# A change to a kernel

A Trainium2 kernel in raw Bass. Each change is traced through the code before it is run; then its result is given, and at the end why.

## The inputs

From the reference program:

~~~python
kernel_name = 'mk_early_fusion_d2_tok_img768_r4_1d703c'
~~~

The reference program's inputs, by name, type and shape:

~~~text
x: float32 [32, 3, 128, 128]
txt: float32 [32, 32, 192]
L0_tok_weight: float32 [192, 3, 16, 16]
L0_tok_move_bias: float32 [3]
L0_attn_Wq: float32 [192, 192]
L0_attn_bq: float32 [192]
L0_attn_Wk: float32 [192, 192]
L0_attn_bk: float32 [192]
L0_attn_Wv: float32 [192, 192]
L0_attn_bv: float32 [192]
L0_attn_Wo: float32 [192, 192]
L0_attn_bo: float32 [192]
L0_ffn_slots: float32 [64, 192]
L0_ffn_scale: float32 [64]
L0_ffn_fc1_weight: float32 [64, 192, 768]
L0_ffn_fc1_bias: float32 [64, 768]
L0_ffn_fc2_weight: float32 [64, 768, 192]
L0_ffn_fc2_bias: float32 [64, 192]
L0_ffn_norm_weight: float32 [192]
L1_attn_Wq: float32 [192, 192]
L1_attn_Wk: float32 [192, 192]
L1_attn_Wv: float32 [192, 192]
L1_ffn_Wr: float32 [192, 8]
L1_ffn_W1: float32 [8, 192, 768]
L1_ffn_b1: float32 [8, 768]
L1_ffn_W2: float32 [8, 768, 192]
L1_ffn_b2: float32 [8, 192]
~~~

## The kernel

This version passes the check below. Parts that the changes do not touch are left out, as marked.

~~~python
from contextlib import ExitStack
import itertools
import numpy as np
import concourse.bass as bass
from concourse import mybir
F32 = mybir.dt.float32
BF16 = mybir.dt.bfloat16
F32R = mybir.dt.float32r
ALU = mybir.AluOpType
ACT = mybir.ActivationFunctionType
AX = mybir.AxisListType
B = 32
T_IMG, T_TXT = 64, 32
T = T_IMG + T_TXT
D = 192
HALF = D // 2
# ... lines 17 to 19 left out
NH, DH = 12, 16
HH = NH // 2
HPAD = 32
HG = 128 // HPAD
NG = NH // HG
TB = T // HPAD
def head_at(r, s):
    return HH * (s // 2) + 2 * r + s % 2
# ... lines 28 to 50 left out
UNROLL = 4
def item(eng, sem, b, per=1):
    eng.wait_ge(sem, b * per + per)
def reused(eng, sem, b, depth, per=1):
    if not isinstance(b, int) or b >= depth:
        eng.wait_ge(sem, b * per - (depth - 1) * per)
def steps(eng, n, stages, unroll=UNROLL, depth=UNROLL):
    last = max(lag for _, lag in stages)
    first = -(-(last + depth) // unroll) * unroll
    for t in range(first):
        for stage, lag in stages:
            if t >= lag:
                stage(t - lag, (t - lag) % unroll)
    end = n // unroll
    with eng.Fori(first // unroll, end) as j:
        for u in range(unroll):
            for stage, lag in stages:
                stage(j * unroll + (u - lag), (u - lag) % unroll)
    for t in range(end * unroll, n + last):
        for stage, lag in stages:
            if t - lag < n:
                stage(t - lag, (t - lag) % unroll)
def few_steps(n, stages, unroll=2):
    for t in range(n + max(lag for _, lag in stages)):
        for stage, lag in stages:
            if 0 <= t - lag < n:
                stage(t - lag, (t - lag) % unroll)
# ... lines 78 to 89 left out
def build(nc, A):
    with ExitStack() as ctx:
        g = Prog(nc)
        def sem(name):
            return ctx.enter_context(nc.semaphore(name))
# ... lines 95 to 100 left out
        g.s_const = sem("s_const")
        g.stats = sb("stats", [T, B, 6])
        g.rstd = sb("rstd", [T, B])
        g.nmr = sb("nmr", [T, B])
# ... lines 105 to 112 left out
        g.s_e, g.s_hi, g.s_lo, g.s_top, g.s_b1r = (sem(n) for n in ("s_e", "s_hi", "s_lo", "s_top", "s_b1r"))
        g.s_x = [sem(f"s_x{i}") for i in range(NX)]
        g.s_add = sem("s_add")
        g.s_ring = [sem(f"s_ring{i}") for i in range(NU)]
        psum = ctx.enter_context(nc.psum_tensor("psum", [128, 8, 512], F32))
        g.ps = psum
        with ExitStack() as lists:
            def small(name, shape):
                return lists.enter_context(nc.sbuf_tensor(name, shape, F32))
            with ExitStack() as layer0:
# ... lines 123 to 126 left out
                g.slT = small0("slT", [HALF, 2, NS])
                with ExitStack() as weights:
                    def weight(name, shape):
                        return weights.enter_context(nc.sbuf_tensor("a_" + name, shape, F32))
                    g.a0 = dict(wqk=weight("wqk", [HALF + 1, 2, 2 * D]), wv=weight("wv", [HALF + 1, 2, D]),
                                wo=weight("wo", [128, 2, D]), bo=weight("bo", [T, D]), hmask=weight("hmask", [HALF, 2]),
# ... lines 133 to 149 left out
def layernorm_scale(eng_v, eng_s, g, s):
    st = g.stats
    mean, half_diff, var, sq = (g.lnt[:, i, :] for i in range(4))
    if eng_v is not None:
        v = eng_v
        v.tensor_tensor(mean, st[:, :, 1], st[:, :, 4], ALU.add).then_inc(s, 1)
        v.tensor_tensor(half_diff, st[:, :, 1], st[:, :, 4], ALU.subtract).then_inc(s, 1)
# ... lines 157 to 163 left out
        v.reciprocal(g.rstd[:, :], sq).then_inc(s, 1)
        v.wait_ge(s, 8)
        v.scalar_tensor_tensor(g.nmr[:, :], mean, -0.5, g.rstd[:, :], ALU.mult, ALU.mult).then_inc(s, 1)
# ... lines 167 to 170 left out
def expert_weights(nc, g, held):
# ... lines 172 to 175 left out
    full = {n: g.flat[:, at:at + size[n]] for n, at in zip(names, itertools.accumulate(size.values(), initial=0))}
# ... lines 177 to 193 left out
def load_attention0(sp, A, g):
    w = g.a0
    sp.dma_start(w["sl"][:, :], A["slots"]).then_inc(g.s_slw, 16)
    sp.dma_start(w["sl_scale"][:, :], A["slot_scale"].unsqueeze(1)).then_inc(g.s_slw, 16)
    sp.dma_start(g.nw[:, :], A["norm_w"].unsqueeze(0).broadcast_to([T, D])).then_inc(g.s_slw, 16)
    sp.dma_start(w["wqk"][0:HALF, :, :], A["a0_wqk"][0:D, :].rearrange("(k p) n -> p k n", k=2)).then_inc(g.s_w0, 16)
    sp.dma_start(w["wqk"][HALF:HALF + 1, 1, :], A["a0_wqk"][D:D + 1, :]).then_inc(g.s_w0, 16)
    sp.dma_start(w["wv"][0:HALF, :, :], A["a0_wv"][0:D, :].rearrange("(k p) n -> p k n", k=2)).then_inc(g.s_w0, 16)
    sp.dma_start(w["wv"][HALF:HALF + 1, 1, :], A["a0_wv"][D:D + 1, :]).then_inc(g.s_w0, 16)
    sp.dma_start(w["wo"][:, :, :], A["a0_wo"].rearrange("(c p) n -> p c n", c=2)).then_inc(g.s_w0, 16)
    sp.dma_start(w["bo"][:, :], A["a0_bo"].unsqueeze(0).broadcast_to([T, D])).then_inc(g.s_w0, 16)
    sp.dma_start(w["hmask"][:, :], A["head_mask"]).then_inc(g.s_w0, 16)
def embed(nc, A, g):
# ... lines 207 to 212 left out
    with ExitStack() as ctx:
        def sem(name):
            return g.phase_sem(name)
# ... lines 216 to 225 left out
        s_w, s_txt = sem("e_w"), sem("e_txt")
        s_x = [sem(f"e_x{c}") for c in range(NCH)]
        s_ones, s_wsign, s_wabs, s_sfps, s_sf = (sem(n) for n in ("e_ones", "e_wsign", "e_wabs", "e_sfps", "e_sf"))
        s_sign, s_row, s_edge, s_tile, s_out, s_stats, s_ln = (
            sem(n) for n in ("e_sign", "e_row", "e_edge", "e_tile", "e_out", "e_stats", "e_ln"))
# ... lines 231 to 246 left out
        def _(pool):
            pool.memset(ones[:, :], 1.0 / KP).then_inc(s_ones, 1)
            pool.wait_ge(s_w, 48)
            for c in range(NCH):
# ... lines 251 to 255 left out
                pool.tensor_tensor(tok, tok, keep[:, :].unsqueeze(2).broadcast_to([128, KC, CH // 8]),
# ... lines 257 to 270 left out
        def _(pe):
# ... lines 272 to 277 left out
            with pe.Fori(0, NCH) as c:
                item(pe, s_edge, c)
                for u in range(TPC):
                    pe.wait_ge(s_out, c * (2 * TPC) + 2 * (u + 1))
                    for k in range(KC):
                        mm = pe.matmul(g.ps[:, u, 0:D], x_sign[:, k, bass.ds(c * CH + u * 128, 128)],
# ... lines 284 to 286 left out
        def _(v):
# ... lines 288 to 291 left out
            def scale_tiles(c):
                for u in range(TPC):
                    v.wait_ge(s_tile, c * TPC + u + 1)
                    for i in range(2):
                        b = c * (2 * TPC) + 2 * u + i
                        v.tensor_tensor(g.h[0:T_IMG, bass.ds(b, 1), :],
                                        g.ps[64 * i:64 * i + 64, u, 0:D].unsqueeze(1),
                                        sf[64 * i:64 * i + 64, :].unsqueeze(1), ALU.mult).then_inc(s_out, 1)
            v.wait_ge(s_txt, 16)
            with v.Fori(0, NCH) as c:
                scale_tiles(c)
                v.wait_ge(s_out, c * SPC + (SPC + 2 * TPC))
                for i in range(SPC):
                    v.bn_stats(g.stats[:, bass.ds(c * SPC + i, 1), :].rearrange("p a s -> p (a s)"),
                               g.h[:, bass.ds(c * SPC + i, 1), :].rearrange("p a d -> p (a d)")).then_inc(s_stats, 1)
            v.wait_ge(s_stats, B)
            layernorm_scale(v, None, g, s_ln)
def attention0(nc, A, g):
    with ExitStack() as ctx:
        def sem(name):
            return g.phase_sem("a_" + name)
        def sb(name, shape, dt=F32):
            return ctx.enter_context(nc.sbuf_tensor("a_" + name, shape, dt))
        wqk, wv, wo, bo, hmask, sl, sl_scale = (
            g.a0[n] for n in ("wqk", "wv", "wo", "bo", "hmask", "sl", "sl_scale"))
        xn = sb("xn", [T, 2, D])
        xT = sb("xT", [HALF + 1, 2, 2, T])
        qT = sb("qT", [HALF, 2, 2, T])
        kT = sb("kT", [HALF, 2, 2, 2, T])
        vv = sb("vv", [T, 4, NH, HPAD])
        p = sb("p", [T, 2, NH, T])
        pT = sb("pT", [T, NG, HG, T])
        oT = sb("oT", [128, 2, T])
        turned = sb("turned", [128, NG, TB, HPAD])
        recip = sb("recip", [128, NG, TB])
        packed = sb("packed", [128, TB, HG, DH])
        sl_junk = sb("sl_junk", [NS, D])
        sl_n = sb("sl_n", [NS, 4])
# ... lines 330 to 344 stand in the diff
        bank_pT = [g.ps[0:T, 6 + r % 2, 0:HG * T] for r in range(NG)]
        block = ctx.enter_context(nc.Block())
        @block.sync
        def _(sp):
            for u in range(NU):
                load_unit(sp, A, g, u)
        @block.gpsimd
        def _(pool):
            pool.memset(vv[:, :, :, :], 1.0).then_inc(s_vset, 1)
# ... lines 354 to 364 stand in the diff
            act.activation(sl_junk[:, :], sl[:, :], ACT.Square, accum_out=sl_n[:, 0:1]).then_inc(s_sl, 1)
            act.wait_ge(s_sl, 1)
            act.activation(sl_n[:, 1:2], sl_n[:, 0:1], ACT.Sqrt).then_inc(s_slroot, 1)
            act.wait_ge(s_vset, 1)
            act.wait_ge(s_w, 7 * 16)
            def x_copy(b, i):
                item(act, s_xTp, b)
# ... lines 372 to 384 stand in the diff
                act.activation(vv[:, i, :, 0:DH],
                               bank_x[0:T, 2 * T:2 * T + D].rearrange("p (h d) -> p h d", d=DH), ACT.Copy).then_inc(s_vs, 1)
# ... lines 387 to 411 stand in the diff
                hb = g.h[:, bass.ds(b, 1), :]
                v.tensor_tensor(hb, bank_out.unsqueeze(1), hb, ALU.add).then_inc(s_res, 1)
                v.wait_ge(s_res, b + 1)
                v.bn_stats(g.stats[:, bass.ds(b, 1), :].rearrange("p a s -> p (a s)"),
                           hb.rearrange("p a d -> p (a d)")).then_inc(s_st, 1)
            def maximum(b, i):
                item(v, s_sc, b)
                v.tensor_reduce(mx[:, i % 2, :].rearrange("p (r h) -> p r h", r=NG), scores, AX.X, ALU.max).then_inc(s_mx, 1)
            def subtract(b, i):
                item(v, s_mx, b)
                reused(v, s_pTp, b, 2, NG)
                v.tensor_tensor(p[:, i % 2, :, :].rearrange("p (r h) t -> p r h t", r=NG), scores,
                                mx[:, i % 2, :].rearrange("p (r h) -> p r h", r=NG).unsqueeze(3).broadcast_to([T, NG, HG, T]),
                                ALU.subtract).then_inc(s_sub, 1)
            def divide(b, i):
                item(v, s_oTp, b)
                reused(v, s_op, b, 1)
                v.transpose(turned[:, :, :, :].rearrange("p r n lane -> p (r n lane)"),
                            bank_oT.rearrange("p r t -> p (r t)")).then_inc(s_sum, 1)
                v.wait_ge(s_sum, 3 * b + 1)
                v.reciprocal(recip[:, :, :], turned[:, :, :, DH]).then_inc(s_sum, 1)
                v.wait_ge(s_sum, 3 * b + 2)
                v.tensor_tensor(packed[:, :, 0:NG, :], turned[:, :, :, 0:DH].rearrange("p r n d -> p n r d"),
                                recip[:, :, :].rearrange("p r n -> p n r").unsqueeze(3).broadcast_to([128, TB, NG, DH]),
                                ALU.mult).then_inc(s_sum, 1)
                v.wait_ge(s_sum, 3 * b + 3)
                v.transpose(oT[:, :, :].rearrange("p c (n lane) -> p n c lane", lane=HPAD),
                            packed[:, :, :, :].rearrange("p n (c r) d -> p n c (r d)", c=2)).then_inc(s_oTs, 1)
            v.memset(packed[:, :, NG, :], 0.0)
            v.wait_ge(s_slroot, 1)
            v.tensor_scalar(sl_n[:, 2:3], sl_n[:, 1:2], EPS, None, ALU.max).then_inc(s_sl, 1)
            v.wait_ge(s_sl, 2)
            v.reciprocal(sl_n[:, 3:4], sl_n[:, 2:3]).then_inc(s_sl, 1)
            v.wait_ge(s_sl, 3)
# ... lines 446 to 452 stand in the diff
        def _(pe):
            pe.wait_ge(g.s_const, 16)
            pe.wait_ge(s_sl, 4)
            for k in range(2):
                mm = pe.transpose(slT_ps[:, k, :], sl[:, k * HALF:(k + 1) * HALF], g.ident[0:NS, 0:NS])
            mm.then_inc(s_slT, 1)
            pe.wait_ge(s_w, 7 * 16)
            pe.wait_ge(s_set, 1)
# ... lines 461 to 485 stand in the diff
                        rows = slice(HPAD * r, HPAD * r + HPAD)
                        mm = pe.matmul(g.ps[0:T, 3 + r, 2 * hf * T:2 * (hf + 1) * T], qT[rows, i % 2, hf, :],
                                       kT[rows, i % 2, hf, :, :].rearrange("p a t -> p (a t)"), start=True, stop=True,
                                       tile_position=(HPAD * r, 0))
                mm.then_inc(s_sc, 1)
            def turn(b, i, r):
# ... lines 492 to 523 stand in the diff
            return ctx.enter_context(nc.sbuf_tensor("m_" + name, shape, dt))
        g.yT = sb("yT", [128, KQ, SH, B])
        g.combT = sb("combT", [128, B, T])
        dispatch(nc, A, g)
        g.y2 = sb("y2", [128, B, D])
        slot_ffn(nc, A, g)
        combine(nc, A, g)
def dispatch(nc, A, g):
    NP = B // 2
    CH = 4
    NQ = B // CH
    with ExitStack() as ctx:
        def sem(name):
            return g.phase_sem("d_" + name)
        def sb(name, shape, dt=F32):
            return ctx.enter_context(nc.sbuf_tensor("d_" + name, shape, dt))
        u = sb("u", [T, B, D])
        junk = sb("junk", [T, D])
        xT = sb("xT", [HALF, 2, 2, 2, T])
        lg = sb("lg", [T, B, NS])
        dm = sb("dm", [NS, 2, CH, T])
        dT = sb("dT", [T, 2, CH, NS])
        cs = sb("cs", [T, 2, 3, CH])
        dsm = sb("dsm", [NS, 2, 3, CH])
        neg_mean = sb("neg_mean", [T, B])
        in_scale = sb("in_scale", [T, B])
        lg_scale = sb("lg_scale", [T, B])
        ss = sb("ss", [T, B])
        root = sb("root", [T, 2, B])
        t_ms = sb("t_ms", [T, B])
        (s_neg, s_u, s_sq, s_xTp, s_xTs, s_raw, s_ms, s_root, s_chain, s_scales, s_lg, s_lgT, s_cmx, s_csub, s_cexp,
         s_csum, s_crs, s_c, s_dmx, s_dsub, s_dexp, s_dsum, s_drs, s_d, s_dTp, s_cTp, s_dTs, s_cTs, s_yp, s_ys) = (
             sem(n) for n in ("neg", "u", "sq", "xTp", "xTs", "raw", "ms", "root", "chain", "scales", "lg", "lgT",
                              "cmx", "csub", "cexp", "csum", "crs", "c", "dmx", "dsub", "dexp", "dsum", "drs", "d",
                              "dTp", "cTp", "dTs", "cTs", "yp", "ys"))
        b_x = [g.ps[0:HALF, i, 0:4 * T].rearrange("p (b k t) -> p b k t", b=2, k=2) for i in range(2)]
        raw = g.ps[0:T, 4:8, :].rearrange("p n (b s) -> p (n b) s", s=NS)
        b_lgT = g.ps[0:NS, 0, 0:CH * T].rearrange("p (b t) -> p b t", b=CH)
# ... lines 562 to 565 left out
        def wide(small, n):
            return small.unsqueeze(2).broadcast_to([small.shape[0], small.shape[1], n])
# ... lines 568 to 570 left out
        def _(v):
            v.tensor_scalar(neg_mean[:, :], g.lnt[:, 0, :], -0.5, None, ALU.mult).then_inc(s_neg, 1)
            v.tensor_tensor(t_ms[:, :], g.rstd[:, :], g.rstd[:, :], ALU.mult).then_inc(s_chain, 1)
# ... lines 574 to 576 left out
            with v.Fori(0, B // UNROLL) as j:
                for i in range(UNROLL):
                    b = j * UNROLL + i
                    v.scalar_tensor_tensor(u[:, bass.ds(b, 1), :], g.h[:, bass.ds(b, 1), :], neg_mean[:, bass.ds(b, 1)],
                                           g.nw[:, :].unsqueeze(1), ALU.add, ALU.mult).then_inc(s_u, 1)
# ... lines 582 to 584 left out
            v.tensor_tensor(in_scale[:, :], in_scale[:, :], g.rstd[:, :], ALU.mult).then_inc(s_chain, 1)
# ... lines 586 to 602 left out
            def dispatch_max(q, i):
# ... lines 604 to 607 left out
                v.tensor_tensor(dm[:, i, :, :], b_lgT, wide(dsm[:, i, 0, :], T), ALU.subtract).then_inc(s_dsub, 1)
# ... lines 609 to 624 left out
            few_steps(NQ, [(dispatch_max, 1), (logits, 0), (scale_turned, 2), (dispatch_sum, 1), (combine_sum, 1)])
        @block.gpsimd
        def _(pool):
            def combine_sub(q, i):
                item(pool, s_cmx, q)
                item(pool, s_lgT, q)
                pool.tensor_tensor(lg[:, chunk(q), :], lg[:, chunk(q), :], wide(cs[:, i, 0, :], NS),
                                   ALU.subtract).then_inc(s_csub, 1)
# ... lines 633 to 639 left out
            few_steps(NQ, [(combine_sub, 0), (scale_d, 1), (scale_c, 1)])
        @block.scalar
        def _(act):
            act.wait_ge(s_ms, 1)
            act.activation(root[:, 0, :], t_ms[:, :], ACT.Sqrt).then_inc(s_root, 1)
            def x_copy(q, i):
                item(act, s_xTp, q)
                reused(act, s_raw, q, 2)
                act.activation(xT[:, i % 2, :, :, :], b_x[i % 2], ACT.Copy).then_inc(s_xTs, 1)
            def square(q, i):
                for b in range(2):
                    act.wait_ge(s_u, q * 2 + b + 1)
                    reused(act, s_sq, q, 1, 2)
                    act.activation(junk[:, :].unsqueeze(1), u[:, bass.ds(q * 2 + b, 1), :], ACT.Square,
                                   accum_out=ss[:, bass.ds(q * 2 + b, 1)]).then_inc(s_sq, 1)
                    act.wait_ge(s_sq, q * 2 + b + 1)
            steps(act, NP, [(x_copy, 1), (square, 0)])
# ... lines 657 to 663 left out
            def turned_copy(q, i):
                item(act, s_cTp, q)
                act.activation(g.combT[:, chunk(q), :], b_cT, ACT.Copy).then_inc(s_cTs, 1)
            def y_copy(q, i):
                item(act, s_yp, q)
                act.activation(g.yT[:, :, :, chunk(q)].rearrange("p k s b -> p b k s"), b_y,
                               ACT.Copy).then_inc(s_ys, 1)
            few_steps(NQ, [(dispatch_exp, 1), (combine_exp, 1), (turned_copy, 2), (y_copy, 3)])
        @block.tensor
        def _(pe):
            def transpose_x(q, i):
                item(pe, s_u, q, 2)
                reused(pe, s_xTs, q, 2)
                for b in range(2):
                    for k in range(2):
                        mm = pe.transpose(b_x[i % 2][:, b, k, :], u[:, q * 2 + b, k * HALF:(k + 1) * HALF],
                                          g.ident[0:T, 0:T])
                mm.then_inc(s_xTp, 1)
            def products(q, i):
                item(pe, s_xTs, q)
                for b in range(2):
                    for k in range(2):
                        mm = pe.matmul(raw[:, q * 2 + b, :], xT[:, i % 2, b, k, :], g.slT[:, k, :], start=(k == 0), stop=(k == 1))
# ... lines 687 to 694 left out
            def transpose_weights(q, i):
# ... lines 696 to 702 left out
                for b in range(CH):
                    for r in range(2):
                        mm = pe.matmul(b_cT[64 * r:64 * r + 64, b, :], lg[:, q * CH + b, :], g.ident[0:T, 0:T],
                                       start=True, stop=True, tile_position=(0, 64 * r))
                mm.then_inc(s_cTp, 1)
            def gather(q, i):
                item(pe, s_dTs, q)
                reused(pe, s_ys, q, 1)
                for b in range(CH):
                    for k in range(KQ):
                        for r in range(2):
                            mm = pe.matmul(b_y[64 * r:64 * r + 64, b, k, :], u[:, q * CH + b, 64 * k:64 * k + 64],
                                           dT[:, i, b, SH * r:SH * (r + 1)], start=True, stop=True,
                                           tile_position=(0, 64 * r))
                mm.then_inc(s_yp, 1)
            few_steps(NP, [(transpose_x, 0), (products, 1)])
            few_steps(NQ, [(transpose_logits, 0), (transpose_weights, 2), (gather, 3)])
def slot_ffn(nc, A, g):
    with ExitStack() as ctx:
        def sem(name):
            return g.phase_sem("f_" + name)
# ... lines 724 to 731 left out
        s_b1, s_b2, s_h1, s_hid_a, s_hid_v, s_hTp, s_hb, s_gelu, s_y2p, s_y2s = (
            sem(n) for n in ("b1", "b2", "h1", "hid_a", "hid_v", "hTp", "hb", "gelu", "y2p", "y2s"))
        s_y2 = [sem(f"y2_{i}") for i in range(2)]
# ... lines 735 to 739 left out
        def _(sp):
            sp.dma_start(b1[:, :, :, :], A["slot_b1"].rearrange("p (g k c) -> p g k c", g=NGR, k=NCK)).then_inc(s_b1, 16)
            for u in range(NU, NGR * PER):
# ... lines 743 to 748 left out
                if u == NU:
                    sp.dma_start(g.y2[NS:2 * NS, :, :], A["fc2_b"].unsqueeze(1).broadcast_to([NS, B, D])).then_inc(s_b2, 16)
            sp.wait_ge(s_b2, 16)
        @block.scalar
        def _(act):
            def evacuate(gr):
                for n in range(2):
# ... lines 756 to 758 left out
                    act.activation(hid[:, 0, n * N2:(n + 1) * N2], b_h[n][0], ACT.Copy).then_inc(s_hid_a, 1)
# ... lines 760 to 778 left out
        def _(v):
# ... lines 780 to 785 left out
            def add_bias(gr):
                for q in range(3):
# ... lines 788 to 790 left out
                    v.tensor_tensor(hT[:, gr % 2, 4 * q:4 * q + 4, :].rearrange("p k (c b) -> p k c b", c=SC),
                                    b_hT[q].rearrange("p (k c b) -> p k c b", k=4, c=SC),
                                    b1[:, gr, 4 * q:4 * q + 4, :].unsqueeze(3).broadcast_to([128, 4, SC, B]),
# ... lines 794 to 801 left out
            for gr in range(NGR):
                add_bias(gr)
# ... lines 804 to 807 left out
        def _(pe):
            def landed(u):
                pe.wait_ge(g.s_ring[u % NU], 16 * (u // NU + 1))
            def first(gr):
# ... lines 812 to 817 left out
                for n in range(2):
                    for k in range(KQ):
                        for c in range(SC):
                            for r in range(2):
                                rows = slice(64 * r, 64 * r + 64)
                                mm = pe.matmul(b_h[n][r][B * c:B * (c + 1), :], g.yT[rows, k, SC * gr + c, :],
                                               w1[c // 2][rows, c % 2, k, n * N2:(n + 1) * N2],
                                               start=(k == 0), stop=(k == KQ - 1), tile_position=(64 * r, B * c))
                    mm.then_inc(s_h1, 1)
            def turn(gr):
                pe.wait_ge(s_hid_a, 2 * gr + 2)
                pe.wait_ge(s_hid_v, 2 * gr + 2)
                for q in range(3):
                    if gr >= 1:
                        pe.wait_ge(s_hb, 3 * (gr - 1) + q + 1)
                    for m in range(4):
                        r, k = (4 * q + m) // FC, (4 * q + m) % FC
                        mm = pe.transpose(b_hT[q][:, 128 * m:128 * (m + 1)], hid[:, r, 128 * k:128 * (k + 1)], g.ident[:, :])
                    mm.then_inc(s_hTp, 1)
            def second(gr):
                for r in range(2):
# ... lines 839 to 843 left out
                    for k in range(FC):
                        for c in range(SC):
                            mm = pe.matmul(b_y[r][B * c:B * (c + 1), :], hT[:, gr % 2, FC * r + k, B * c:B * (c + 1)],
                                           w2[:, c, k, :], start=(k == 0), stop=(k == FC - 1), tile_position=(0, B * c))
                    mm.then_inc(s_y2p, 1)
            first(0)
            for gr in range(NGR):
                turn(gr)
# ... lines 852 to 854 left out
def combine(nc, A, g):
    NB = 8
    with ExitStack() as ctx:
        def sem(name):
            return g.phase_sem("c_" + name)
        s_mm, s_res, s_st, s_ln = (sem(n) for n in ("mm", "res", "st", "ln"))
        block = ctx.enter_context(nc.Block())
        @block.tensor
        def _(pe):
            for b in range(B):
                if b >= NB:
                    pe.wait_ge(s_res, b - NB + 1)
                pe.matmul(g.ps[0:T, b % NB, 0:D], g.combT[:, b, :], g.y2[:, b, :], start=True, stop=True).then_inc(s_mm, 1)
        @block.vector
        def _(v):
            for b in range(B + 1):
                if b < B:
                    v.wait_ge(s_mm, b + 1)
                    v.tensor_tensor(g.h[:, b, :], g.ps[0:T, b % NB, 0:D], g.h[:, b, :], ALU.add).then_inc(s_res, 1)
                if b >= 1:
                    v.wait_ge(s_res, b)
# ... lines 876 to 881 left out
def attention1(nc, A, g):
    with ExitStack() as ctx:
        def sem(name):
            return g.phase_sem("b_" + name)
        def sb(name, shape, dt=F32):
            return ctx.enter_context(nc.sbuf_tensor("b_" + name, shape, dt))
        wqkv = sb("wqkv", [HALF, 2, 3 * D])
# ... lines 889 to 892 left out
        xn = sb("xn", [T, 2, D])
        xT = sb("xT", [HALF, 2, 2, T])
        vv = sb("vv", [T, 4, D])
        ra = sb("ra", [T, 2, 2 * D])
        rb = sb("rb", [T, 2, 2 * D])
        qkT = sb("qkT", [HALF, 2, 4, T])
        p = sb("p", [T, 2, T])
        pT = sb("pT", [T, 2, T])
        sc = sb("sc", [T, 4, 4])
        hn = sb("hn", [T, 4, D])
        hT = sb("hT", [HALF, 2, 2, T])
        wr = sb("wr", [HALF, 2, NE])
        ones = sb("ones", [HALF, T])
        s_keep, s_hTp, s_hTs, s_gp, s_gs, s_ones, s_cs = (
            sem(n) for n in ("keep", "hTp", "hTs", "gp", "gs", "ones", "cs"))
        (s_w, s_xn, s_xTp, s_xTs, s_qk, s_v, s_vs, s_ra, s_rot, s_rTp, s_rTs, s_sc, s_msk, s_mx, s_nm, s_exp, s_rs,
         s_pTp, s_pTs, s_o, s_res, s_st, s_ln) = (sem(n) for n in (
             "w", "xn", "xTp", "xTs", "qk", "v", "vs", "ra", "rot", "rTp", "rTs", "sc", "msk", "mx", "nm", "exp", "rs",
             "pTp", "pTs", "o", "res", "st", "ln"))
        b_x = g.ps[0:HALF, 0, 0:2 * T].rearrange("p (k t) -> p k t", k=2)
        b_qk = g.ps[0:T, 1, 0:2 * D]
        b_v = g.ps[0:T, 2, 0:D]
        b_rT = g.ps[0:HALF, 3, 0:4 * T].rearrange("p (m t) -> p m t", m=4)
# ... lines 916 to 918 left out
        b_hT = g.ps[0:HALF, 7, 0:2 * T].rearrange("p (k t) -> p k t", k=2)
# ... lines 920 to 938 left out
        def _(v):
            v.wait_ge(s_w, 6 * 16)
            def norm_input(b, i):
                reused(v, s_xTp, b, 2)
                v.tensor_scalar(xn[:, i % 2, :].unsqueeze(1), g.h[:, bass.ds(b, 1), :], g.rstd[:, bass.ds(b, 1)],
                                g.nmr[:, bass.ds(b, 1)], ALU.mult, ALU.add).then_inc(s_xn, 1)
# ... lines 945 to 953 left out
            def soften(b, i):
                k = i % 2
                item(v, s_sc, b)
                reused(v, s_pTp, b, 2)
# ... lines 958 to 965 left out
            def residual(b, i):
# ... lines 967 to 970 left out
                v.scalar_tensor_tensor(hn[:, i, :].unsqueeze(1), b_o.unsqueeze(1), sc[:, i, 3:4], g.h[:, bass.ds(b, 1), :],
                                       ALU.mult, ALU.add).then_inc(s_res, 1)
            def statistics(b, i):
                item(v, s_res, b)
                v.bn_stats(g.stats[:, bass.ds(b, 1), :].rearrange("p a s -> p (a s)"), hn[:, i, :]).then_inc(s_st, 1)
            def gate_copy(b, i):
                item(v, s_gp, b)
                v.tensor_copy(g.lg[:, bass.ds(b, 1), :], b_g.unsqueeze(1)).then_inc(s_gs, 1)
            v.wait_ge(s_cs, 1)
            v.tensor_copy(g.colsum[:, :], b_cs).then_inc(s_cs, 1)
            steps(v, B, [(residual, 5), (norm_input, 0), (gate_copy, 7), (statistics, 5), (inverse, 4), (rotate, 2),
# ... lines 982 to 985 left out
        def _(pool):
            pool.memset(ones[:, :], 1.0).then_inc(s_ones, 1)
            def keep(b, i):
                item(pool, s_res, b)
                pool.tensor_copy(g.h[:, bass.ds(b, 1), :], hn[:, i, :].unsqueeze(1)).then_inc(s_keep, 1)
# ... lines 991 to 994 left out
            def split_low(b, i):
                n = b - SPLIT_AT
                if 0 <= n < len(g.pieces):
                    _, full, hi, lo = g.pieces[n]
                    pool.wait_ge(g.s_hi, n + 1)
                    pool.tensor_tensor(lo, full, hi.bitcast(F32), ALU.subtract).then_inc(g.s_lo, 1)
            few_steps(B, [(keep, 5), (add_parts, 2), (split_low, 1)], UNROLL)
        @block.scalar
        def _(act):
            def x_copy(b, i):
                item(act, s_xTp, b)
                reused(act, s_v, b, 2)
                act.activation(xT[:, i % 2, :, :], b_x, ACT.Copy).then_inc(s_xTs, 1)
            def r_copy(b, i):
                item(act, s_rTp, b)
                reused(act, s_sc, b, 2)
                act.activation(qkT[:, i % 2, :, :], b_rT, ACT.Copy).then_inc(s_rTs, 1)
            def p_copy(b, i):
                item(act, s_pTp, b)
                reused(act, s_o, b, 2)
                act.activation(pT[:, i % 2, :], b_pT, ACT.Copy).then_inc(s_pTs, 1)
            def v_copy(b, i):
                item(act, s_v, b)
                reused(act, s_o, b, 4)
                act.activation(vv[:, i, :], b_v, ACT.Copy).then_inc(s_vs, 1)
            def exponent(b, i):
                item(act, s_nm, b)
                reused(act, s_res, b, 4)
                act.activation(p[:, i % 2, :], p[:, i % 2, :], ACT.Exp, scale=SCALE, bias=sc[:, i, 1:2],
                               accum_out=sc[:, i, 2:3]).then_inc(s_exp, 1)
            def h_copy(b, i):
                item(act, s_hTp, b)
                reused(act, s_gp, b, 2)
                act.activation(hT[:, i % 2, :, :], b_hT, ACT.Copy).then_inc(s_hTs, 1)
            def split_high(b, i):
# ... lines 1030 to 1032 left out
                if 0 <= n < len(g.pieces):
                    _, full, hi, _ = g.pieces[n]
                    act.activation(hi, full, ACT.Copy).then_inc(g.s_hi, 1)
            def tail_top(b, i):
                n = b - SPLIT_AT
                if 0 <= n < len(g.pieces) and g.pieces[n][0]:
                    _, _, hi, lo = g.pieces[n]
                    act.wait_ge(g.s_lo, n + 1)
                    act.activation(lo[0:64], hi[0:64].bitcast(F32), ACT.Copy).then_inc(g.s_top, 1)
            few_steps(B, [(x_copy, 1), (r_copy, 3), (p_copy, 4), (h_copy, 6), (v_copy, 2), (exponent, 3), (split_high, 0),
                          (tail_top, 3)],
                      UNROLL)
            layernorm_scale(None, act, g, s_ln)
        @block.tensor
        def _(pe):
# ... lines 1048 to 1052 left out
            def transpose_x(b, i):
                item(pe, s_xn, b)
                reused(pe, s_xTs, b, 1)
                for k in range(2):
                    mm = pe.transpose(b_x[:, k, :], xn[:, i % 2, k * HALF:(k + 1) * HALF], g.ident[0:T, 0:T])
                mm.then_inc(s_xTp, 1)
            def transpose_qk(b, i):
                item(pe, s_rot, b)
                reused(pe, s_rTs, b, 1)
                for m in range(4):
                    mm = pe.transpose(b_rT[:, m, :], ra[:, i % 2, m * HALF:(m + 1) * HALF], g.ident[0:T, 0:T])
                mm.then_inc(s_rTp, 1)
            def transpose_p(b, i):
                item(pe, s_exp, b)
                reused(pe, s_pTs, b, 1)
                pe.transpose(b_pT, p[:, i % 2, :], g.ident[0:T, 0:T]).then_inc(s_pTp, 1)
            def project(b, i):
                item(pe, s_xTs, b)
                reused(pe, s_ra, b, 1)
                for k in range(2):
                    mm = pe.matmul(b_qk, xT[:, i % 2, k, :], wqkv[:, k, 0:2 * D], start=(k == 0), stop=(k == 1))
                mm.then_inc(s_qk, 1)
            def project_v(b, i):
                reused(pe, s_vs, b, 1)
                for k in range(2):
                    mm = pe.matmul(b_v, xT[:, i % 2, k, :], wqkv[:, k, 2 * D:3 * D], start=(k == 0), stop=(k == 1))
                mm.then_inc(s_v, 1)
            def score(b, i):
# ... lines 1081 to 1084 left out
                mm.then_inc(s_sc, 1)
            def attend(b, i):
                item(pe, s_pTs, b)
                item(pe, s_vs, b)
                reused(pe, s_res, b, 1)
                pe.matmul(b_o, pT[:, i % 2, :], vv[:, i, :], start=True, stop=True).then_inc(s_o, 1)
            def turn_h(b, i):
                item(pe, s_res, b)
                reused(pe, s_hTs, b, 1)
                reused(pe, s_gs, b, 1)
                for k in range(2):
                    mm = pe.transpose(b_hT[:, k, :], hn[:, i, k * HALF:(k + 1) * HALF], g.ident[0:T, 0:T])
# ... lines 1097 to 1103 left out
            steps(pe, B, [(gate, 7), (transpose_x, 1), (project, 2), (transpose_qk, 3), (transpose_p, 4), (turn_h, 6),
                          (project_v, 2), (score, 3), (attend, 4)])
def route(nc, A, g):
    with ExitStack() as ctx:
        def sem(name):
            return g.phase_sem("r1_" + name)
        def sb(name, shape, dt=F32):
            return ctx.enter_context(nc.sbuf_tensor("r1_" + name, shape, dt))
        iota, padrow, before, tokid = g.iota, g.padrow, g.before, g.tokid
# ... lines 1113 to 1115 left out
        both = sb("both", [T, B, NE])
# ... lines 1117 to 1132 left out
        s_b1, s_b1h, s_b1l = sem("b1"), sem("b1h"), sem("b1l")
# ... lines 1134 to 1141 left out
        s_h, s_zero, s_norm, s_tab = (sem(n) for n in ("h", "zero", "norm", "tab"))
        s_ones, s_v, s_d, s_ex, s_both, s_pre, s_occ, s_info, s_ohp, s_part, s_chi, s_clo, s_list = (
            sem(n) for n in ("ones", "v", "d", "ex", "both", "pre", "occ", "info", "ohp", "part", "chi", "clo", "list"))
# ... lines 1145 to 1165 left out
        def _(pool):
# ... lines 1167 to 1169 left out
            pool.tensor_tensor(b1_lo[:, :], b1s[:, :], b1_hi[:, :].bitcast(F32), ALU.subtract).then_inc(s_b1l, 1)
# ... lines 1171 to 1177 left out
            for q in range(NP):
# ... lines 1179 to 1181 left out
                pool.tensor_tensor(info[:, q % 2, :, 1, :], occ, tokid[:, cols].unsqueeze(2).broadcast_to([T, PART, NTILES]),
                                   ALU.mult).then_inc(s_info, 1)
                pool.tensor_tensor(info[:, q % 2, :, 3, :], occ, c_lo[:, q // half, cols].bitcast(F32).unsqueeze(
                    2).broadcast_to([T, PART, NTILES]), ALU.mult).then_inc(s_info, 1)
        @block.scalar
        def _(act):
# ... lines 1188 to 1190 left out
            act.activation(b1_hi[:, :], b1s[:, :], ACT.Copy).then_inc(s_b1h, 1)
            act.wait_ge(s_h, 16)
            with act.Fori(0, B // UNROLL) as j:
                for i in range(UNROLL):
                    hb = g.h[:, bass.ds(j * UNROLL + i, 1), :]
                    act.activation(hb, hb, ACT.Identity, scale=g.rstd[:, bass.ds(j * UNROLL + i, 1)],
                                   bias=g.nmr[:, bass.ds(j * UNROLL + i, 1)]).then_inc(s_norm, 1)
            act.wait_ge(s_tab, 10 * 16)
            for _, full, hi, _ in g.late_pieces:
                act.activation(hi, full, ACT.Copy).then_inc(g.s_hi, 1)
        @block.vector
        def _(v):
            done = [0]
            def link(ins):
                done[0] += 1
                ins.then_inc(s_v, 1)
                v.wait_ge(s_v, done[0])
            def wide(x, n):
                return x.unsqueeze(2).broadcast_to([x.shape[0], x.shape[1], n])
            v.wait_ge(g.s_rw, 64)
            v.wait_ge(s_ones, 1)
            link(v.tensor_tensor(g.lg[:, :, :], g.lg[:, :, :], wide(g.rstd[:, :], NE), ALU.mult))
            link(v.tensor_tensor(key[:, :, :], wide(g.nmr[:, :], NE),
                                 g.colsum[:, :].unsqueeze(1).broadcast_to([T, B, NE]), ALU.mult))
            link(v.tensor_tensor(g.lg[:, :, :], g.lg[:, :, :], key[:, :, :], ALU.add))
            experts = iota[0:T, 0:NE].unsqueeze(1).broadcast_to([T, B, NE])
# ... lines 1217 to 1225 left out
            v.tensor_tensor(ex[:, :], m[:, 1, :], m[:, 0, :], ALU.subtract).then_inc(s_d, 1)
# ... lines 1227 to 1240 left out
            link(v.tensor_tensor(n_, upto_, start, ALU.subtract))
# ... lines 1242 to 1245 left out
            link(v.tensor_tensor(shift, ctiles, tiles, ALU.subtract))
            link(v.scalar_tensor_tensor(shift, shift, 128.0, start, ALU.mult, ALU.subtract))
            link(v.tensor_tensor(pos[:, :, :], cum[:, :, :], cnt[:, :, :], ALU.subtract))
# ... lines 1249 to 1260 left out
            v.tensor_tensor(c_lo[:, :, :], c[:, :, :], c_hi[:, :, :].bitcast(F32), ALU.subtract).then_inc(s_clo, 1)
            for q in range(NP):
# ... lines 1263 to 1265 left out
                v.tensor_tensor(info[:, q % 2, :, 0, :], iota[0:T, 0:NTILES].unsqueeze(1).broadcast_to([T, PART, NTILES]),
                                wide(flat(tile)[:, cols], NTILES), ALU.is_equal).then_inc(s_occ, 1)
                v.tensor_tensor(ohp[:, q % 2, :, :], iota[0:T, :].unsqueeze(1).broadcast_to([T, PART, 128]),
# ... lines 1269 to 1272 left out
            link(v.tensor_tensor(tge[:, :, :], wide(iota[0:T, 0:NTILES], NE),
                                 ctiles.unsqueeze(1).broadcast_to([T, NTILES, NE]), ALU.is_ge))
# ... lines 1275 to 1295 left out
def expert_tiles(nc, A, g):
    with ExitStack() as ctx:
        def sem(name):
            return g.phase_sem("x_" + name)
# ... lines 1300 to 1311 left out
        (s_b2, s_mem, s_one, s_lo_v, s_sum, s_xTp, s_xh, s_xl, s_h1, s_r0, s_r1, s_hTp, s_hh, s_hl, s_y, s_ya, s_ys) = (
            sem(n) for n in ("b2", "mem", "one", "lo_v", "sum", "xTp", "xh", "xl", "h1", "r0", "r1", "hTp", "hh", "hl", "y", "ya",
# ... lines 1314 to 1324 left out
        def _(sp):
            sp.dma_start(b2[:, :, :], A["moe_b2"].unsqueeze(0).broadcast_to([128, NE, D])).then_inc(s_b2, 16)
        @block.gpsimd
        def _(pool):
# ... lines 1329 to 1332 left out
            for t in range(NTILES + 4):
                if t < NTILES:
                    if t >= NX:
                        pool.wait_ge(s_xTp, t - NX + 1)
                    pool.indirect_dma_start(out=xg[:, t % NX, :], out_offset=None, in_=A["xtab"][:, :],
                                            in_offset=bass.IndirectOffsetOnAxis(ap=g.idx[:, t:t + 1], axis=0)
                                            ).then_inc(s_x[t % NX], 16)
                if t == NX - 1:
                    for n in on_pool:
                        pool.wait_ge(g.s_hi, n_early + n + 1)
                        _, full, hi, lo = g.late_pieces[n]
                        pool.tensor_tensor(lo, full, hi.bitcast(F32), ALU.subtract).then_inc(g.s_lo, 1)
# ... lines 1345 to 1354 left out
        def _(act):
            def x_copy(i, u):
                item(act, s_xTp, i)
                reused(act, s_h1, i, 1, 2)
                act.activation(x_hi[:, :, :], b_x, ACT.Copy).then_inc(s_xh, 1)
# ... lines 1360 to 1363 left out
            def turn_copy(i, u):
                reused(act, s_y, i, 1)
                for n in range(2):
                    act.wait_ge(s_hTp, i * 2 + n + 1)
                    act.activation(h_hi[:, 3 * n:3 * n + 3, :], b_hT[n], ACT.Copy).then_inc(s_hh, 1)
            def weigh(i, u):
                item(act, s_ya, i)
                act.activation(ys[:, u % 2, :], ys[:, u % 2, :], ACT.Copy,
                               scale=g.cw[:, bass.ds(i, 1)]).then_inc(s_ys, 1)
            steps(act, NTILES, [(relu, 1), (x_copy, 0), (turn_copy, 1), (weigh, 2)])
        @block.vector
        def _(v):
            for n in on_vector:
                v.wait_ge(g.s_hi, n_early + n + 1)
                _, full, hi, lo = g.late_pieces[n]
                v.tensor_tensor(lo, full, hi.bitcast(F32), ALU.subtract).then_inc(s_lo_v, 1)
            v.wait_ge(s_b2, 16)
            def x_rest(i, u):
                item(v, s_xh, i)
                v.tensor_tensor(x_lo[:, 0, :], b_x[:, 0, :], x_hi[:, 0, :].bitcast(F32), ALU.subtract)
                v.tensor_tensor(x_lo[0:64, 1, :], b_x[0:64, 1, :], x_hi[0:64, 1, :].bitcast(F32),
                                ALU.subtract).then_inc(s_xl, 1)
# ... lines 1386 to 1389 left out
            def turn_rest(i, u):
                for n in range(2):
                    v.wait_ge(s_hh, i * 2 + n + 1)
                    v.tensor_tensor(h_lo[:, 3 * n:3 * n + 3, :], b_hT[n], h_hi[:, 3 * n:3 * n + 3, :].bitcast(F32),
                                    ALU.subtract).then_inc(s_hl, 1)
            def add_bias(i, u):
# ... lines 1396 to 1405 left out
        def _(pe):
# ... lines 1407 to 1416 left out
            def transpose_x(i, u):
# ... lines 1418 to 1424 left out
                mm.then_inc(s_xTp, 1)
# ... lines 1426 to 1435 left out
            def turn(i, u):
                item(pe, s_r0, i)
                item(pe, s_r1, i)
                reused(pe, s_hl, i, 1, 2)
                for n in range(2):
                    for k in range(3):
                        c = 3 * n + k
                        mm = pe.transpose(b_hT[n][:, k, :], hid[:, c * 128:(c + 1) * 128], g.ident[:, :])
                    mm.then_inc(s_hTp, 1)
# ... lines 1445 to 1525 left out
~~~

## The check

Each version is built for the chip and then run in the instruction-level simulator with its race detector on. The run must end, and the outputs must be finite and agree with the reference within bounds. A version can fail by a data race, a semaphore race, a deadlock, NaN or inf, wrong values, a read of memory that it has not written, or a refusal by the build. The simulator fills memory that was never written with NaN and refuses most reads of bytes that still belong to an earlier tile.

## Change 1, to the kernel above

~~~diff
--- before.py
+++ after.py
@@ -330,15 +330,16 @@
         mx = sb("mx", [T, 2, NH])
         s_w, s_slw = g.s_w0, g.s_slw
         s_set, s_vset = sem("set"), sem("vset")
-        s_xn, s_bo, s_xTp, s_xTs, s_qkp, s_vp, s_qks, s_vs = (
-            sem(n) for n in ("xn", "bo", "xTp", "xTs", "qkp", "vp", "qks", "vs"))
+        s_xn, s_bo, s_xTp, s_xTs, s_qp, s_kp, s_vp, s_qs, s_ks, s_vs = (
+            sem(n) for n in ("xn", "bo", "xTp", "xTs", "qp", "kp", "vp", "qs", "ks", "vs"))
         s_sc, s_mx, s_sub, s_exp, s_sum = (sem(n) for n in ("sc", "mx", "sub", "exp", "sum"))
         s_pTp, s_pTs, s_oTp, s_oTs, s_op, s_res, s_st, s_ln = (
             sem(n) for n in ("pTp", "pTs", "oTp", "oTs", "op", "res", "st", "ln"))
         s_sl, s_slroot, s_slT = (sem(n) for n in ("sl", "slroot", "slT"))
         slT_ps = g.ps[0:HALF, 7, 0:2 * NS].rearrange("p (k s) -> p k s", k=2)
         bank_x = g.ps[:, 0, :]
-        bank_qk = g.ps[0:HALF, 1, 0:4 * T].rearrange("p (m t) -> p m t", t=T)
+        bank_q = g.ps[0:HALF, 1, 0:2 * T].rearrange("p (m t) -> p m t", t=T)
+        bank_k = g.ps[0:HALF, 1, 2 * T:4 * T].rearrange("p (m t) -> p m t", t=T)
         bank_oT = g.ps[:, 2, 0:NG * T].rearrange("p (r t) -> p r t", t=T)
         bank_out = g.ps[0:T, 2, NG * T:NG * T + D]
         scores = g.ps[0:T, 3:6, 0:HG * T].rearrange("p r (h t) -> p r h t", t=T)
@@ -354,11 +355,15 @@
             pool.wait_ge(s_vset, 1)
             pool.memset(xT[HALF:HALF + 1, :, 1, :], 1.0).then_inc(s_set, 1)
             pool.wait_ge(s_w, 7 * 16)
+            def norm_input(b, i):
+                reused(pool, s_xTp, b, 2)
+                pool.tensor_scalar(xn[:, i % 2, :].unsqueeze(1), g.h[:, bass.ds(b, 1), :], g.rstd[:, bass.ds(b, 1)],
+                                   g.nmr[:, bass.ds(b, 1)], ALU.mult, ALU.add).then_inc(s_xn, 1)
             def add_bias(b, i):
                 item(pool, s_xn, b)
                 hb = g.h[:, bass.ds(b, 1), :]
                 pool.tensor_tensor(hb, hb, bo[:, :].unsqueeze(1), ALU.add).then_inc(s_bo, 1)
-            steps(pool, B, [(add_bias, 0)])
+            few_steps(B, [(norm_input, 0), (add_bias, 0)], UNROLL)
         @block.scalar
         def _(act):
             act.wait_ge(s_slw, 48)
@@ -372,13 +377,16 @@
                 reused(act, s_vp, b, 2)
                 act.activation(xT[0:HALF, i % 2, :, :],
                                bank_x[0:HALF, 0:2 * T].rearrange("p (k t) -> p k t", k=2), ACT.Copy).then_inc(s_xTs, 1)
-            def qk_copy(b, i):
-                item(act, s_qkp, b)
+            def q_copy(b, i):
+                item(act, s_qp, b)
                 reused(act, s_sc, b, 2)
-                act.activation(qT[:, i % 2, :, :], bank_qk[:, 0:2, :], ACT.Copy)
+                act.activation(qT[:, i % 2, :, :], bank_q[:, :, :], ACT.Copy).then_inc(s_qs, 1)
+            def k_copy(b, i):
+                item(act, s_kp, b)
+                reused(act, s_sc, b, 2)
                 for par in range(2):
-                    ins = act.activation(kT[:, i % 2, :, par, :], bank_qk[:, 2:4, :], ACT.Copy, scale=hmask[:, par:par + 1])
-                ins.then_inc(s_qks, 1)
+                    ins = act.activation(kT[:, i % 2, :, par, :], bank_k[:, :, :], ACT.Copy, scale=hmask[:, par:par + 1])
+                ins.then_inc(s_ks, 1)
             def v_copy(b, i):
                 item(act, s_vp, b)
                 reused(act, s_oTp, b, 4)
@@ -387,25 +395,20 @@
             def exponent(b, i):
                 item(act, s_sub, b)
                 act.activation(p[:, i % 2, :, :], p[:, i % 2, :, :], ACT.Exp, scale=DH ** -0.5).then_inc(s_exp, 1)
-            def p_copy(b, rounds):
-                for r in rounds:
-                    act.wait_ge(s_pTp, b * NG + r + 1)
-                    reused(act, s_oTp, b, 1)
-                    act.activation(pT[:, r, :, :], bank_pT[r].rearrange("p (h t) -> p h t", t=T),
-                                   ACT.Copy).then_inc(s_pTs, 1)
+            def p_copy(b, r):
+                act.wait_ge(s_pTp, b * NG + r + 1)
+                reused(act, s_oTp, b, 1)
+                act.activation(pT[:, r, :, :], bank_pT[r].rearrange("p (h t) -> p h t", t=T), ACT.Copy).then_inc(s_pTs, 1)
             def p_copy_first(b, i):
-                p_copy(b, (0, 1))
+                p_copy(b, 0)
+                p_copy(b, 1)
             def p_copy_last(b, i):
-                p_copy(b, (2,))
-            steps(act, B, [(exponent, 3), (qk_copy, 1), (v_copy, 1), (p_copy_first, 3), (x_copy, 0),
-                           (p_copy_last, 3)])
+                p_copy(b, 2)
+            steps(act, B, [(x_copy, 0), (p_copy_first, 3), (q_copy, 1), (p_copy_last, 3), (k_copy, 1), (v_copy, 1),
+                           (exponent, 2)])
             layernorm_scale(None, act, g, s_ln)
         @block.vector
         def _(v):
-            def norm_input(b, i):
-                reused(v, s_xTp, b, 2)
-                v.tensor_scalar(xn[:, i % 2, :].unsqueeze(1), g.h[:, bass.ds(b, 1), :], g.rstd[:, bass.ds(b, 1)],
-                                g.nmr[:, bass.ds(b, 1)], ALU.mult, ALU.add).then_inc(s_xn, 1)
             def residual(b, i):
                 item(v, s_op, b)
                 item(v, s_bo, b)
@@ -446,7 +449,7 @@
             v.tensor_scalar(sl[:, :], sl[:, :], sl_n[:, 3:4], sl_scale[:, 0:1], ALU.mult, ALU.mult).then_inc(s_sl, 1)
             v.wait_ge(s_slT, 1)
             v.tensor_copy(g.slT[:, :, :], slT_ps).then_inc(s_sl, 1)
-            few_steps(B, [(divide, 4), (residual, 5), (norm_input, 0), (maximum, 2), (subtract, 2)], UNROLL)
+            few_steps(B, [(divide, 4), (maximum, 2), (residual, 4), (subtract, 2)], UNROLL)
             v.wait_ge(s_st, B)
             layernorm_scale(v, None, g, s_ln)
         @block.tensor
@@ -461,25 +464,34 @@
             pe.wait_ge(s_sl, 5)
             def transpose_x(b, i):
                 item(pe, s_xn, b)
-                reused(pe, s_vs, b, 1)
+                reused(pe, s_vs, b, 2)
+                reused(pe, s_xTs, b, 1)
                 for hf in range(2):
                     mm = pe.transpose(bank_x[0:HALF, hf * T:(hf + 1) * T], xn[:, i % 2, hf * HALF:(hf + 1) * HALF],
                                       g.ident[0:T, 0:T])
                 mm.then_inc(s_xTp, 1)
-            def project(b, i):
+            def project(bank, xk, m):
+                pe.matmul(bank[:, m % 2, :], wqk[0:HALF, 0, m * HALF:(m + 1) * HALF], xT[0:HALF, xk, 0, :],
+                          start=True, stop=False)
+                return pe.matmul(bank[:, m % 2, :], wqk[:, 1, m * HALF:(m + 1) * HALF], xT[:, xk, 1, :],
+                                 start=False, stop=True)
+            def project_q(b, i):
                 item(pe, s_xTs, b)
-                reused(pe, s_qks, b, 1)
+                reused(pe, s_ks, b, 1)
+                for m in range(2):
+                    mm = project(bank_q, i % 2, m)
+                mm.then_inc(s_qp, 1)
+            def project_kv(b, i):
+                item(pe, s_qs, b)
+                for m in range(2, 4):
+                    mm = project(bank_k, i % 2, m)
+                mm.then_inc(s_kp, 1)
+                pe.wait_ge(s_xTs, min(b + 2, B) if isinstance(b, int) else b + 2)
                 k = i % 2
-                for m in range(4):
-                    pe.matmul(bank_qk[:, m, :], wqk[0:HALF, 0, m * HALF:(m + 1) * HALF], xT[0:HALF, k, 0, :],
-                              start=True, stop=False)
-                    mm = pe.matmul(bank_qk[:, m, :], wqk[:, 1, m * HALF:(m + 1) * HALF], xT[:, k, 1, :],
-                                   start=False, stop=True)
-                mm.then_inc(s_qkp, 1)
                 pe.matmul(bank_x[0:T, 2 * T:2 * T + D], xT[0:HALF, k, 0, :], wv[0:HALF, 0, :], start=True, stop=False)
                 pe.matmul(bank_x[0:T, 2 * T:2 * T + D], xT[:, k, 1, :], wv[:, 1, :], start=False, stop=True).then_inc(s_vp, 1)
             def score(b, i):
-                item(pe, s_qks, b)
+                item(pe, s_ks, b)
                 reused(pe, s_sub, b, 1)
                 for hf in range(2):
                     for r in range(NG):
@@ -492,32 +504,32 @@
                 for j in range(HG):
                     mm = pe.transpose(bank_pT[r][:, j * T:(j + 1) * T], p[:, i % 2, r * HG + j, :], g.ident[0:T, 0:T])
                 mm.then_inc(s_pTp, 1)
-            def values(b, i, r):
-                pe.wait_ge(s_pTs, b * NG + r + 1)
-                for j in range(HG):
-                    mm = pe.matmul(bank_oT[HPAD * j:HPAD * (j + 1), r, :], vv[:, i, head_at(r, j), :], pT[:, r, j, :],
-                                   start=True, stop=True, tile_position=(0, HPAD * j))
-                return mm
             def turn_first(b, i):
                 item(pe, s_exp, b)
                 reused(pe, s_pTs, b, 1, NG)
                 turn(b, i, 0)
                 turn(b, i, 1)
-            def attend(b, i):
+            def turn_last(b, i):
+                pe.wait_ge(s_pTs, b * NG + 1)
+                turn(b, i, 2)
+            def values(b, i):
                 item(pe, s_vs, b)
-                reused(pe, s_res, b, 2)
+                item(pe, s_pTs, b, NG)
+                reused(pe, s_res, b, 1)
                 reused(pe, s_oTs, b, 1)
-                values(b, i, 0)
-                turn(b, i, 2)
-                values(b, i, 1)
-                values(b, i, 2).then_inc(s_oTp, 1)
+                for r in range(NG):
+                    for j in range(HG):
+                        mm = pe.matmul(bank_oT[HPAD * j:HPAD * (j + 1), r, :], vv[:, i, head_at(r, j), :], pT[:, r, j, :],
+                                       start=True, stop=True, tile_position=(0, HPAD * j))
+                mm.then_inc(s_oTp, 1)
             def output(b, i):
                 item(pe, s_oTs, b)
                 reused(pe, s_res, b, 1)
                 for c in range(2):
                     mm = pe.matmul(bank_out, oT[:, c, :], wo[:, c, :], start=(c == 0), stop=(c == 1))
                 mm.then_inc(s_op, 1)
-            steps(pe, B, [(project, 1), (turn_first, 3), (score, 2), (transpose_x, 0), (attend, 3), (output, 4)])
+            steps(pe, B, [(values, 4), (score, 2), (transpose_x, 0), (turn_first, 3), (output, 4), (project_q, 1), (turn_last, 3),
+                          (project_kv, 1)])
 def soft_moe(nc, A, g):
     with ExitStack() as ctx:
         def sb(name, shape, dt=F32):
~~~

### Trace

1. Hunks in order.
- H1: `s_qkp`, `s_qks` become `s_qp`, `s_kp`, `s_qs`, `s_ks`; `bank_qk` splits into `bank_q` (bank 1, columns 0:192) and `bank_k` (bank 1, 192:384).
- H2: `norm_input` moves to GpSimd (`xn`, `g.h`, `g.rstd`, `g.nmr`, `s_xTp`, `s_xn`); `few_steps` replaces `steps`.
- H3: `qk_copy` splits into `q_copy` and `k_copy`.
- H4: `p_copy` takes one round; ScalarE order and lags change; VectorE loses `norm_input`.
- H5: VectorE order becomes divide 4, maximum 2, residual 4, subtract 2.
- H6: `transpose_x` waits change; `project_q`, `project_kv` with a wait on `s_xTs`; `score` waits on `s_ks`.
- H7: `turn_last`, merged `values`, new TensorE order.

2. Per-tick programs after the change. `reused(.., depth)` waits for `b*per-(depth-1)*per`.
- PE tick t: values(t-4), score(t-2), transpose_x(t), turn_first(t-3), output(t-4), project_q(t-1), turn_last(t-3), project_kv(t-1).
- ACT: x_copy(t), p_copy_first(t-3), q_copy(t-1), p_copy_last(t-3), k_copy(t-1), v_copy(t-1), exponent(t-2).
- DVE: divide(t-4), maximum(t-2), residual(t-4), subtract(t-2).
- `steps` with last=4: first=8, `Fori(2, 8)` covers t=8..31, tail t=32..35. On PE, `project_kv` has symbolic b=7..30, so b+2 ≤ 32; b=31 is an int and gives min(33,32)=32. `s_xTs` reaches 32, so the wait can be met.

3. GpSimd `norm_input`. All operands are fp32 SBUF; none is in PSUM. The builder's acceptance of two pointer scalars on GpSimd is not stated by the Trainium skill; the scalars have one dtype and start at partition 0. `xn[:, b%2]` is rewritten after `s_xTp >= b-1`, meaning transpose_x(b-2) is done. `add_bias(b)` waits `s_xn >= b+1` before it overwrites `h[b]`. `g.rstd`/`g.nmr` come from `embed`'s block; the block boundary is not printed. Progress: norm(b) needs only the PE tick b-2.

4. Is there a cycle? One tick t, followed by hand.
- values(t-4) needs `s_vs >= t-3` (ACT tick t-3), `s_pTs >= 3(t-4)+3` (p_copy_last at ACT tick t-1), `s_res >= t-4` (residual(t-5), DVE tick t-1), `s_oTs >= t-4` (DVE tick t-1).
- score(t-2) needs k_copy(t-2) (ACT t-1) and subtract(t-3) (DVE t-1).
- transpose_x(t) needs v_copy(t-2) and x_copy(t-1).
- turn_first(t-3) needs exponent(t-3), the last item of ACT tick t-1, which needs subtract(t-3), which needs score(t-3) at PE t-1 and residual(t-5), after output(t-5) at PE t-1.
- output(t-4) needs divide(t-4), first on DVE tick t, after values(t-4).
- turn_last needs p_copy(t-3, 0), after x_copy(t) and turn_first. x_copy(t) needs `s_vp >= t-1`, from project_kv(t-2).
- project_kv(t-1) needs q_copy(t-1), which follows p_copy_first, then `s_xTs >= t+1` from x_copy(t).
- DVE subtract(t-2) needs `s_pTp >= 3(t-3)`, all turns of t-4, from PE t-1.
Every wait points to an earlier item, so no cycle forms.

5. Bank 1. project_q(b) waits `s_ks >= b`, so k_copy(b-1) is done. q_copy(b-1) is done because project_kv(b-1) waited on `s_qs >= b`. project_kv(b) waits `s_qs >= b+1`, so the `bank_k` write follows the `bank_q` read. k_copy(b) waits `s_kp`. `start=True` clears bits only, and each group finishes before the next opens. `qT`/`kT` slots: `s_sc >= b-1`. score(b) is ordered after q_copy(b) through project_kv(b)'s wait on PE itself. Bank 1 holds.

6. Bank 0, the transposed x at columns 0:192 and v at 192:384, partitions 0:96 for both. The old `reused(pe, s_vs, b, 1)` made transpose_x(b) wait for v_copy(b-1). The new line is `reused(pe, s_vs, b, 2)`, `s_vs >= b-1`, only v_copy(b-2). Can v_copy(b-1) read bank 0 while transpose_x(b) writes it?
- In PE order transpose_x(t) precedes project_kv(t-1) within tick t, and v_copy(t-1) needs `s_vp >= t` from that later matmul. So v_copy(b-1) comes after transpose_x(b).
- The next writer is transpose_x(t+1), which waits `s_vs >= t`: v_copy(t-1) done. For t=5: transpose_x(6) waits `s_vs >= 5`, the fifth increment being v_copy(4).
- b=1: `reused` depth 2 skips the wait, and v_copy(0) depends on project_kv(0), later in tick 1.
- The v matmul of b waits `s_xTs >= b+2`, so x_copy(b+1) has left the bank. x_copy(b+2) needs transpose_x(b+2), issued after it. v_copy(b-1) is covered by transpose_x(b+1)'s wait, earlier on PE in the same tick.
- Tail: tick 32 has no transpose_x(32). project_kv(31) writes `bank_x[0:T, 2T:2T+D]`, last read by v_copy(30). Is that ordered? Among the waits PE passes in tick 32 are: values(28) `s_vs >= 29`; score(30) `s_ks >= 31`, k_copy(30), which precedes v_copy(30) on ACT; turn_first(29) `s_exp >= 30`, exponent(29), which follows v_copy(30) in ACT tick 31; project_kv(31) `s_qs >= 32`, q_copy(31) in ACT tick 32. The Trainium skill, "PSUM — Partial Sum Buffer", states that the ScalarE queue is strict FIFO, and several semaphore-carrying ACT instructions lie after the read. The same page states that engine-attached increments signal completion; these are attached. The order rests on FIFO, not on a direct `s_vs` wait.

7. `xT` slot b%2: x_copy(b) waits `s_vp >= b-1`, the last matmul of project_kv(b-2). Matmuls complete in program order, by that PSUM page, so the q and k reads are covered too. The v matmuls of b read slot b%2 while x_copy(b+1) fills the other one.

8. Banks 6/7 and `pT`. turn(b,0) → bank 6, turn(b,1) → bank 7, turn(b,2) → bank 6. turn_first waits `s_pTs >= 3b`. turn_last waits `s_pTs >= 3b+1`, so round 0 has left bank 6; round 1 reads bank 7. Line 491's successor in `turn` is not altered. p_copy(b,r) waits `s_oTp >= b`, values(b-1) at the head of PE tick b+3: reachable and closing the `pT` overwrite. values(b) waits for all three copies. `vv` slot b%4: `s_oTp >= b-3`, values(b-4) at PE tick b, ahead of v_copy at ACT tick b+1.

9. Bank 2 holds `bank_oT` and `bank_out`. values(b) waits residual(b-1) (`s_res >= b`) and divide(b-1). output(b) waits `s_oTs >= b+1`, after divide's transpose read. residual(b) waits `s_op`, and values(b+1) waits for it. divide(b) rewrites `oT` after `s_op >= b`. No PE write overlaps a DVE read.

10. `p` and `mx`. subtract(b) writes `p[b%2]` after all turns of b-2; exponent(b) waits `s_sub`; turns wait `s_exp`. maximum(b) rewrites `mx[b%2]`, read by subtract(b-2); it waits `s_sc >= b+1`, and score(b) waited `s_sub >= b`, subtract(b-1). residual now sits between maximum and subtract and touches bank 2, `h`, `stats` only. `bn_stats(b)` writes `stats`, which norm_input does not read.

11. Semaphore steps. Each new semaphore has one incrementing engine, one increment per item. `s_xn` moves wholly to GpSimd. Arithmetic is unchanged: `bank[:, m % 2]` maps m=2,3 to the old columns 192:384.

12. Weighing. No cycle, no count mismatch and no bank overlap was found. The riskiest new access is the v matmul into bank 0, closed by `pe.wait_ge(s_xTs, ... b + 2)` with `reused(pe, s_vs, b, 2)`; at b=31 it leans on ScalarE FIFO behind `s_qs >= 32`. Second comes the GpSimd `tensor_scalar` with pointer scalars. The forecast is a pass, with a reported race the likeliest alternative.

Verdict before the run: it passes the check (chance of passing: 74 in 100).

### Result

The version passed the check. It also gave the right result on a Trainium2 chip.

## Why change 1 passed

A near version failed with a data race:

~~~text
PsumBankConflict: PSUM bank conflict (core 0): PE WRITE(psum) and the earlier Activation READ(psum) both use PSUM bank 0, partitions 0-31, and nothing orders them: the earlier instruction is Activation instruction #30 and engine PE is only synchronized with Activation instructions through #29.
Prior Instruction I-686 : ACT Activation wait:S[a_xTp]>=1 out=[dt.float32@a_xT_set:[[384, 96], [1, 192]]] in=[dt.float32@psum_set:[[4096, 96], [1, 192]], 0, 1, 0] func=ActivationFunctionType.Copy  update:S[a_xTs]++1
[cut]
~~~

From that version to this one:

~~~diff
--- before.py
+++ after.py
@@ -466,4 +466,5 @@
                 item(pe, s_xn, b)
                 reused(pe, s_vs, b, 2)
+                reused(pe, s_xTs, b, 1)
                 for hf in range(2):
                     mm = pe.transpose(bank_x[0:HALF, hf * T:(hf + 1) * T], xn[:, i % 2, hf * HALF:(hf + 1) * HALF],
~~~

PSUM bank 0 is the tight place: `transpose_x` writes `bank_x[0:HALF, 0:2 * T]`, `x_copy` reads it, and the v matmuls and `v_copy` use the same bank. In the kernel before the change, `project(b-1)` stood ahead of `transpose_x(b)` in TensorE's tick, so its `item(pe, s_xTs, b)` had already waited for x_copy(b-1). The new order puts `transpose_x` ahead of `project_q`, and that cover is gone.

For b ≥ 2 the new wait in project_kv(b-2), `s_xTs >= b`, restores it one tick earlier. For b = 1 there is no project_kv(-1), `reused(pe, s_vs, b, 2)` is skipped, and tick 1 has no other wait before the transpose except `s_xn >= 2`, which GpSimd gives without waiting on ScalarE, since `reused(pool, s_xTp, b, 2)` is skipped at b = 1. Only `reused(pe, s_xTs, b, 1)`, here `s_xTs >= 1`, orders transpose_x(1) after x_copy(0).

The near version lacks that line. Its message names the read, I-686 with `wait:S[a_xTp]>=1`, which is x_copy(0); the PE write is cut off, but the code fixes it: transpose_x(0) comes before that read and the v matmul of item 0 waits for `s_xTs >= 2`, which leaves transpose_x(1). The Trainium skill, "PSUM — Partial Sum Buffer", states that two engines on one bank and quadrant at once raise a collision error with wrong reads, so PSUM must be guarded by bank. The near version on a chip: not run.

The trace in hindsight. Steps 4 to 6 decided it: no cycle, banks 0 and 1 ordered. The last sentence of step 7 is wrong on timing: the v matmuls of b wait for `s_xTs >= b+2`, so x_copy(b+1) has finished before they start. Step 6 misses one pair, transpose_x(b) writing over x_copy(b-1)'s read; the wait appears only in step 4, as "needs ... x_copy(t-1)", and its sole necessity at b = 1 goes unnoticed, so step 12 names the v matmul as riskiest instead. Step 3 rested on the unprinted block boundary and on builder acceptance. The result settles that the build accepts the GpSimd `tensor_scalar` with two pointer scalars, and that the checker accepts the tail order of project_kv(31) after v_copy(30) through later ScalarE increments.

To carry over. When a raw Bass change reorders the stages of a software pipeline, list every read and write pair on each shared PSUM bank and test the first trips separately. There, lagged stages have not yet run and `reused` waits are skipped, so an order inherited from another stage's wait can be missing.
